# A change to a kernel

A Trainium2 kernel in Tile for eight cores. Each change is traced through the code before it is run; then its result is given, and at the end why.

## The inputs

From the reference program:

~~~python
kernel_name = 'mk_seq_postln_d1_jaxref_r4_b77ff8'
~~~

The reference program's inputs, by name, type and shape, before any split over the cores:

~~~text
L0_attn_x: bfloat16 [4, 1024, 256]
L0_attn_W_in: bfloat16 [256, 1160]
L0_attn_conv_w: bfloat16 [640, 4]
L0_attn_conv_b: bfloat16 [640]
L0_attn_dt_bias: bfloat16 [8]
L0_attn_A_log: bfloat16 [8]
L0_attn_D: bfloat16 [8]
L0_attn_norm_w: bfloat16 [512]
L0_attn_W_out: bfloat16 [512, 256]
L0_ffn_sg: bfloat16 [704, 256]
L0_ffn_su: bfloat16 [704, 256]
L0_ffn_sd: bfloat16 [256, 704]
L0_ffn_rg: bfloat16 [7, 704, 256]
L0_ffn_ru: bfloat16 [7, 704, 256]
L0_ffn_rd: bfloat16 [7, 256, 704]
L0_ffn_wr: bfloat16 [7, 256]
L0_ffn_rb: bfloat16 [7]
~~~

## The kernel

This version passes the check below. Lines that stand in the diff are not repeated here, as marked.

~~~python
import contextlib
# ... lines 2 to 7 stand in the diff
U32 = mybir.dt.uint32
ACT = mybir.ActivationFunctionType
ALU = mybir.AluOpType
GROUPS = [list(range(8))]
def input_shard_spec():
    return {}
def kernel(tc, ins, outs):
    nc = tc.nc
# ... lines 16 to 30 stand in the diff
            G.tensor_scalar(out=t[:], in0=src, scalar1=eps, scalar2=None, op0=ALU.add)
            G.tensor_tensor(out=dst[:], in0=t[:], in1=mhalf[:], op=ALU.pow)
        pid_sp = SP.partition_id()
        cw = cp.tile([128, 5, 4], BF, name="cw")
        SP.dma_start(out=cw[:], in_=ins["L0_attn_conv_w"][:, :].rearrange("(t p) k -> p t k", p=128))
        xt = bp.tile([128, 4, 256], BF, name="xt")
        SP.dma_start(out=xt[:], in_=x_d[bass.ds(pid_sp * 512, 512), :].rearrange("(c p) d -> p c d", p=128))
        W = bp.tile([128, 2, 1160], BF, name="W")
        SP.dma_start(out=W[:], in_=ins["L0_attn_W_in"][:, :].rearrange("(k p) n -> p k n", p=128))
        hal = cp.tile([128, 256], BF, name="hal")
        V.memset(hal[:], 0.0)
        hb = (pid_sp // 2) * 1024 + (pid_sp % 2) * 509
        SP.dma_start(out=hal[0:3, :], in_=x_d[bass.ds(hb, 3), :])
        pidi = cp.tile([128, 1], U32, name="pidi")
        S.dma_start(out=pidi[:], in_=nc.partition_id_tensor[:, :].partition_broadcast(128))
        alog = cp.tile([128, 8], BF, name="alog")
        S.dma_start(out=alog[:], in_=ins["L0_attn_A_log"][:].partition_broadcast(128))
        dtb8 = cp.tile([128, 8], BF, name="dtb8")
# ... lines 49 to 55 stand in the diff
        V.memset(cbr[:], 0.0)
        SP.dma_start(out=cbr[0:1, :], in_=ins["L0_attn_conv_b"][:].unsqueeze(0))
# ... lines 58 to 67 stand in the diff
        es = pid_sp % 7
        es_g = G.partition_id() % 7
        for nm, rt, sh in (("g", "L0_ffn_rg", "L0_ffn_sg"), ("u", "L0_ffn_ru", "L0_ffn_su")):
            a = eflat[:, noff:noff + 1536].rearrange("p (t h) -> p t h", t=6)
            b = eflat[:, noff + 1536:noff + 3072].rearrange("p (t h) -> p t h", t=6)
            noff += 3072
            ra = ins[rt][bass.ds(es, 1), :, :].squeeze(0)
            SP.dma_start(out=a[:, 0:5, :], in_=ra[0:640, :].rearrange("(t p) h -> p t h", p=128))
            G.dma_start(out=a[0:64, 5, :], in_=ins[rt][bass.ds(es_g, 1), :, :].squeeze(0)[640:704, :])
            rs_ = ins[sh]
            SP.dma_start(out=b[:, 0:5, :], in_=rs_[0:640, :].rearrange("(t p) h -> p t h", p=128))
            G.dma_start(out=b[0:64, 5, :], in_=rs_[640:704, :])
            own[nm] = (a, b)
        da = eflat[:, noff:noff + 1536].rearrange("p (k i) -> p k i", k=2)
        db = eflat[:, noff + 1536:noff + 3072].rearrange("p (k i) -> p k i", k=2)
        SP.dma_start(out=da[:, :, 0:704], in_=ins["L0_ffn_rd"][bass.ds(es, 1), :, :].squeeze(0).rearrange("(k p) i -> p k i", p=128))
# ... lines 84 to 98 stand in the diff
        G.affine_select(out=e127[:], in_=e127[:], pattern=[[0, 128]], base=-127, channel_multiplier=1, compare_op=ALU.is_equal, fill=0.0)
        maskt = cp.tile([128, 4, 128], BF, name="maskt")
        G.memset(maskt[:], 0.0)
        G.affine_select(out=maskt[:], in_=maskt[:], pattern=[[0, 4], [1, 128]], base=0, channel_multiplier=-1, compare_op=ALU.is_ge, fill=-1e38)
        hio3 = cp.tile([128, 8, 128], BF, name="hio")
        hio = hio3[:]
        G.iota(hio, pattern=[[1, 8], [0, 128]], base=0, channel_multiplier=0, allow_small_or_imprecise_dtypes=True)
        pio = cp.tile([128, 1], I32, name="pio")
        G.iota(pio[:], pattern=[[0, 1]], base=0, channel_multiplier=1)
        pb = cp.tile([128, 4], I32, name="pb")
        V.tensor_scalar(out=pb[:, 0:1], in0=pio[:], scalar1=7, scalar2=None, op0=ALU.bitwise_and)
        V.tensor_scalar(out=pb[:, 1:2], in0=pio[:], scalar1=3, scalar2=3, op0=ALU.arith_shift_right, op1=ALU.bitwise_and)
        V.tensor_scalar(out=pb[:, 2:3], in0=pio[:], scalar1=5, scalar2=None, op0=ALU.arith_shift_right)
        V.tensor_scalar(out=pb[:, 3:4], in0=pidi[:].bitcast(I32), scalar1=1, scalar2=None, op0=ALU.bitwise_and)
        pf = cp.tile([128, 4], F32, name="pf")
        V.tensor_copy(out=pf[:], in_=pb[:])
        pidf = cp.tile([128, 1], F32, name="pidf")
        V.tensor_copy(out=pidf[:], in_=pidi[:].bitcast(I32))
        rm = cp.tile([128, 4], F32, name="rm")
        chm = cp.tile([128, 4], F32, name="chm")
        for r in range(4):
            V.tensor_scalar(out=rm[:, r:r + 1], in0=pf[:, 1:2], scalar1=float(r), scalar2=None, op0=ALU.is_equal)
            V.tensor_scalar(out=chm[:, r:r + 1], in0=pf[:, 2:3], scalar1=float(r), scalar2=None, op0=ALU.is_equal)
        mE = cp.tile([128, 1], F32, name="mE")
        V.tensor_add(out=mE[:], in0=rm[:, 0:1], in1=rm[:, 2:3])
        mO = cp.tile([128, 1], F32, name="mO")
        V.tensor_add(out=mO[:], in0=rm[:, 1:2], in1=rm[:, 3:4])
        m01 = cp.tile([128, 1], F32, name="m01")
        V.tensor_add(out=m01[:], in0=rm[:, 0:1], in1=rm[:, 1:2])
        m23 = cp.tile([128, 1], F32, name="m23")
        V.tensor_scalar(out=m23[:], in0=m01[:], scalar1=-1.0, scalar2=1.0, op0=ALU.mult, op1=ALU.add)
        nm23 = cp.tile([128, 1], F32, name="nm23")
        V.tensor_scalar(out=nm23[:], in0=m23[:], scalar1=-1.0, scalar2=None, op0=ALU.mult)
        delta = cp.tile([128, 8, 128], BF, name="delta")
        V.tensor_scalar(out=delta[:], in0=hio, scalar1=pf[:, 0:1], scalar2=None, op0=ALU.is_equal)
        d8 = cp.tile([128, 8], F32, name="d8")
        V.tensor_copy(out=d8[:].unsqueeze(2), in_=delta[:, :, 0:1])
        t8 = cp.tile([128, 8], F32, name="t8")
        dtb = cp.tile([128, 1], F32, name="dtb")
        V.tensor_tensor(out=t8[:], in0=d8[:], in1=dtb8[:], op=ALU.mult)
        V.reduce_sum(out=dtb[:], in_=t8[:], axis=mybir.AxisListType.X)
        t8b = cp.tile([128, 8], F32, name="t8b")
        alg = cp.tile([128, 1], F32, name="alg")
        V.tensor_tensor(out=t8b[:], in0=d8[:], in1=alog[:], op=ALU.mult)
        V.reduce_sum(out=alg[:], in_=t8b[:], axis=mybir.AxisListType.X)
        eA = cp.tile([128, 1], F32, name="eA")
        S.preload_act_table_set("natural_log_exp_and_others")
        S.activation(out=eA[:], in_=alg[:], func=ACT.Exp)
        negA = cp.tile([128, 1], F32, name="negA")
        V.tensor_scalar(out=negA[:], in0=eA[:], scalar1=-1.0, scalar2=None, op0=ALU.mult)
        D8f = cp.tile([128, 8], F32, name="D8f")
        V.tensor_copy(out=D8f[:], in_=D8[:])
        dd_ = cp.tile([128, 8, 128], BF, name="ddiag")
        for h in range(8):
            V.tensor_scalar(out=dd_[:, h, :], in0=idb[:], scalar1=D8f[:, h:h + 1], scalar2=None, op0=ALU.mult)
        is7 = cp.tile([128, 1], F32, name="is7")
        V.tensor_scalar(out=is7[:], in0=pidf[:], scalar1=7.0, scalar2=None, op0=ALU.is_equal)
        n7 = cp.tile([128, 1], F32, name="n7")
        V.tensor_scalar(out=n7[:], in0=is7[:], scalar1=-1.0, scalar2=1.0, op0=ALU.mult, op1=ALU.add)
        idA = cp.tile([128, 128], BF, name="idA")
# ... lines 159 to 164 stand in the diff
        for k in range(4):
            for t in range(4):
                T.matmul(cps[k][:, t * 128:(t + 1) * 128], lhsT=cw[:, t, k:k + 1].to_broadcast([128, 128]), rhs=idb[:], start=True, stop=True)
            S.activation(out=cwb[:, k, 0:512], in_=cps[k][:], func=ACT.Copy)
        c4 = mm_ps(name="cw4")
        for k in range(4):
            T.matmul(c4[:, k * 128:(k + 1) * 128], lhsT=cw[:, 4, k:k + 1].to_broadcast([128, 128]), rhs=idb[:], start=True, stop=True)
        S.activation(out=cwb[:, :, 512:640], in_=c4[:].rearrange("p (k c) -> p k c", k=4), func=ACT.Copy)
        Wk = pre[:, 0:5120].rearrange("p (t k c) -> p t k c", t=2, k=4)
        for kt in range(2):
            for k in range(4):
                V.tensor_tensor(out=Wk[:, kt, k, :], in0=W[:, kt, 512:1152], in1=cwb[:, k, :], op=ALU.mult)
        Wdt = cp.tile([128, 2, 4, 8], BF, name="Wdt")
        for kt in range(2):
            V.tensor_copy(out=Wdt[:, kt], in_=W[:, kt, 1152:1160].unsqueeze(1).to_broadcast([128, 4, 8]))
        xT = bp.tile([128, 2, 516], BF, name="xT")
        hm = cp.tile([128, 256], BF, name="hm")
        V.tensor_scalar(out=hm[:], in0=hal[:], scalar1=pf[:, 3:4], scalar2=None, op0=ALU.mult)
        for kt in range(2):
            ps = tp_ps(name="xtp")
            for c in range(4):
                T.transpose(ps[:, c * 128:(c + 1) * 128], xt[:, c, kt * 128:(kt + 1) * 128], idb[:])
            V.tensor_copy(out=xT[:, kt, 3:515], in_=ps[:])
            ph = tp_ps(shape=(128, 128), name="htp")
            T.transpose(ph[:], hm[:, kt * 128:(kt + 1) * 128], idb[:])
            V.tensor_copy(out=xT[:, kt, 0:3], in_=ph[:, 0:3])
        pdt = mm_ps(shape=(128, 128), name="pdt")
        for c in range(4):
            for kt in range(2):
                T.matmul(pdt[32 * c:32 * c + 32, :], lhsT=Wdt[:, kt].rearrange("p r h -> p (r h)"), rhs=xT[:, kt, 3 + 128 * c:131 + 128 * c], start=(kt == 0), stop=(kt == 1))
        def ct(name, dt=F32):
            return cp.tile([128, 128], dt, name=name)
        av = ct("av")
        S.activation(out=av[:], in_=pdt[:], func=ACT.Abs, bias=dtb[:])
        vp = ct("vp")
        V.tensor_scalar(out=vp[:], in0=pdt[:], scalar1=dtb[:], scalar2=0.0, op0=ALU.add, op1=ALU.max)
        ee = ct("ee")
        S.activation(out=ee[:], in_=av[:], func=ACT.Exp, scale=-1.0)
        lnw = ct("lnw")
        S.activation(out=lnw[:], in_=ee[:], func=ACT.Ln, bias=1.0)
        dm = ct("dm")
        V.tensor_scalar(out=dm[:], in0=ee[:], scalar1=1.0, scalar2=-1.0, op0=ALU.add, op1=ALU.add)
        mk = ct("mk")
        V.tensor_scalar(out=mk[:], in0=dm[:], scalar1=0.0, scalar2=None, op0=ALU.is_equal)
        V.tensor_add(out=dm[:], in0=dm[:], in1=mk[:])
        rec = ct("rec")
        V.reciprocal(out=rec[:], in_=dm[:])
        V.tensor_mul(out=rec[:], in0=rec[:], in1=lnw[:])
        V.tensor_add(out=rec[:], in0=rec[:], in1=mk[:])
        V.tensor_mul(out=rec[:], in0=rec[:], in1=ee[:])
        dt = ct("dt")
        V.tensor_add(out=dt[:], in0=rec[:], in1=vp[:])
        aa = ct("aa")
        V.tensor_scalar(out=aa[:], in0=dt[:], scalar1=negA[:], scalar2=None, op0=ALU.mult)
        zero = ct("zero")
        V.memset(zero[:], 0.0)
        cum = ct("cum")
        V.tensor_tensor_scan(out=cum[:], data0=aa[:], data1=zero[:], initial=0.0, op0=ALU.add, op1=ALU.min)
        hi = ct("hi", BF)
        V.tensor_copy(out=hi[:], in_=cum[:])
        lo = ct("lo", BF)
        V.tensor_tensor(out=lo[:], in0=cum[:], in1=hi[:], op=ALU.subtract)
        pc = ct("pc", BF)
        V.tensor_scalar(out=pc[:], in0=hi[:], scalar1=mE[:], scalar2=None, op0=ALU.mult)
        V.scalar_tensor_tensor(out=pc[:], in0=lo[:], scalar=mO[:], in1=pc[:], op0=ALU.mult, op1=ALU.add)
        lh = ct("lh", BF)
        V.tensor_scalar(out=lh[:], in0=pc[:], scalar1=nm23[:], scalar2=m01[:], op0=ALU.mult, op1=ALU.add)
        vr = ct("vr", BF)
        V.tensor_scalar(out=vr[:], in0=pc[:], scalar1=m01[:], scalar2=m23[:], op0=ALU.mult, op1=ALU.add)
        lhc = cp.tile([128, 4, 128], BF, name="lhc")
        for c in range(4):
            V.tensor_scalar(out=lhc[:, c, :], in0=lh[:], scalar1=chm[:, c:c + 1], scalar2=None, op0=ALU.mult)
        rhD = cp.tile([128, 8, 128], BF, name="rhD")
        V.tensor_tensor(out=rhD[:], in0=delta[:], in1=vr[:].unsqueeze(1).to_broadcast([128, 8, 128]), op=ALU.mult)
        ec = ct("ec")
        S.activation(out=ec[:], in_=cum[:], func=ACT.Exp)
        dec = ct("dec")
        S.activation(out=dec[:], in_=cum[:], func=ACT.Exp, scale=-1.0, bias=cum[:, 127:128])
        V.tensor_mul(out=dec[:], in0=dec[:], in1=dt[:])
        t4 = ct("t4")
        V.tensor_scalar(out=t4[:], in0=ec[:], scalar1=rm[:, 0:1], scalar2=None, op0=ALU.mult)
        V.scalar_tensor_tensor(out=t4[:], in0=dt[:], scalar=rm[:, 1:2], in1=t4[:], op0=ALU.mult, op1=ALU.add)
        V.scalar_tensor_tensor(out=t4[:], in0=dec[:], scalar=rm[:, 2:3], in1=t4[:], op0=ALU.mult, op1=ALU.add)
        ptm = mm_ps(shape=(128, 128), name="ptm")
        T.transpose(ptm[:], t4[:], idf[:])
        tm = cp.tile([128, 4, 4, 8], F32, name="tm")
        V.tensor_copy(out=tm[:].rearrange("p c r h -> p (c r h)"), in_=ptm[:])
        pcd = mm_ps(shape=(128, 32), name="pcd")
        T.matmul(pcd[:].rearrange("p (c h) -> p c h", c=4), lhsT=e127[:], rhs=tm[:, :, 0, :], start=True, stop=True)
        cd = cp.tile([128, 4, 4], F32, name="cd")
        pcd3 = pcd[:].rearrange("p (c h) -> p c h", c=4)
        V.tensor_copy(out=cd[0:64], in_=pcd3[0:64, :, 0:4])
        V.tensor_copy(out=cd[64:128], in_=pcd3[64:128, :, 4:8])
        cpd = cp.tile([128, 4, 4], F32, name="cpd")
# ... lines 259 to 266 stand in the diff
            np_ = 128
            for (a, b, n) in blocks:
                kk, mp = a.shape[0], a.shape[1]
                np_ = min(np_, mp)
                T.matmul(ps[0:mp, off:off + n], lhsT=a, rhs=idA[0:kk, 0:n], start=True, stop=False)
                T.matmul(ps[0:mp, off:off + n], lhsT=b, rhs=idB[0:kk, 0:n], start=False, stop=True)
                off += n
            S.activation(out=dst, in_=ps[0:np_, 0:off], func=ACT.Copy)
        for kt in range(2):
            hs = slice(kt * 128, kt * 128 + 128)
            ga, gb = own["g"]
            ua, ub = own["u"]
            for j in (0, 2):
                wtrans(mgu[:, kt, 2 * j:2 * j + 4, :].rearrange("p a b -> p (a b)"),
                       [(ga[:, j, hs], gb[:, j, hs], 128), (ua[:, j, hs], ub[:, j, hs], 128),
                        (ga[:, j + 1, hs], gb[:, j + 1, hs], 128), (ua[:, j + 1, hs], ub[:, j + 1, hs], 128)])
            wtrans(mgu[:, kt, 8:11, :].rearrange("p a b -> p (a b)"),
                   [(ga[:, 4, hs], gb[:, 4, hs], 128), (ua[:, 4, hs], ub[:, 4, hs], 128),
                    (ga[0:64, 5, hs], gb[0:64, 5, hs], 64), (ua[0:64, 5, hs], ub[0:64, 5, hs], 64)])
        for j in (0, 2):
            wtrans(mdn[:, j:j + 2, :].rearrange("p a b -> p (a b)"),
                   [(da[:, k, i * 128:(i + 1) * 128], db[:, k, i * 128:(i + 1) * 128], 128) for i in (j, j + 1) for k in (0, 1)])
        wtrans(mdn[:, 4, :], [(da[:, k, 512:640], db[:, k, 512:640], 128) for k in (0, 1)])
        wtrans(mdn[0:64, 5, :], [(da[:, k, 640:704], db[:, k, 640:704], 128) for k in (0, 1)])
        hbuf = bp.tile([128, 256], BF, name="hbuf")
        G.memset(mdn[64:128, 5, :], 0.0)
        cc = stack.enter_context(tc.collective(replica_groups=GROUPS, shared_outs=[egu[:], edn[:], hall[:], oall[:]], sems=7))
        sg_, sd_, sh_, so_ = cc.sems[0], cc.sems[1], cc.sems[2], cc.sems[3:7]
        n0 = cc.remote_dma_broadcast_einops(egu[:], mgu[:].rearrange("p k a b -> p (k a b)"), remote_sem=sg_, repeat="R p f -> S p R f")
        n1 = cc.remote_dma_broadcast_einops(edn[:], mdn[:].rearrange("p a b -> p (a b)"), remote_sem=sd_, repeat="R p f -> S p R f")
        Ls = []
        for c in range(4):
            pd = d_ps()
            for hh in range(2):
                sl = slice(hh * 512, hh * 512 + 512)
                T.matmul(pd[:, sl], lhsT=lhc[:, c, :], rhs=rhD[:, 4 * hh:4 * hh + 4, :].rearrange("p a b -> p (a b)"), start=True, stop=False)
                T.matmul(pd[:, sl], lhsT=idb[:], rhs=maskt[:].rearrange("p a b -> p (a b)"), start=False, stop=True)
            L = bp.tile([128, 8, 128], BF, name=f"L{c}")
            lastL = S.activation(out=L[:].rearrange("p a b -> p (a b)"), in_=pd[:], func=ACT.Exp)
            Ls.append(L)
        zs = na[:, 0:2048].rearrange("p (c n) -> p c n", c=4)
        xs = na[:, 2048:4096].rearrange("p (c n) -> p c n", c=4)
        bcs = na[:, 4096:4608].rearrange("p (c n) -> p c n", c=4)
        bT = bp.tile([64, 4, 128], BF, name="bT")
        cT = na[:, 4608:5120].rearrange("p (c n) -> p c n", c=4)
        xdt = bp.tile([128, 4, 512], BF, name="xdt")
        xw = bp.tile([128, 4, 512], BF, name="xw")
        hl = na[:, 5120:7168].bitcast(F32).rearrange("p (c n) -> p c n", c=4)
        for c in range(4):
            pbc = mm_ps(shape=(128, 128), name="pbc")
            T.matmul(pbc[:], lhsT=onesb[:], rhs=cbr[:, 512:640], start=True, stop=False)
            px = mm_ps(name="px")
            T.matmul(px[:], lhsT=onesb[:], rhs=cbr[:, 0:512], start=True, stop=False)
            for k in range(4):
                for kt in range(2):
                    l = xT[:, kt, 128 * c + k:128 * c + k + 128]
                    last = (k == 3 and kt == 1)
                    T.matmul(px[:], lhsT=l, rhs=Wk[:, kt, k, 0:512], start=False, stop=last)
                    T.matmul(pbc[:], lhsT=l, rhs=Wk[:, kt, k, 512:640], start=False, stop=last)
            with tc.issue_after(lastL.ins):
                S.activation(out=bcs[:, c, :], in_=pbc[:], func=ACT.Silu)
                S.activation(out=xs[:, c, :], in_=px[:], func=ACT.Silu)
            pz = mm_ps(name="pz")
            for kt in range(2):
                T.matmul(pz[:], lhsT=xT[:, kt, 3 + 128 * c:131 + 128 * c], rhs=W[:, kt, 0:512], start=(kt == 0), stop=(kt == 1))
            with tc.issue_after(lastL.ins):
                S.activation(out=zs[:, c, :], in_=pz[:], func=ACT.Silu)
            pb_ = tp_ps(shape=(128, 128), name="bctp")
            T.transpose(pb_[:], bcs[:, c, :], idb[:])
            V.tensor_copy(out=bT[:, c, :], in_=pb_[0:64, :])
            V.tensor_copy(out=cT[0:64, c, :], in_=pb_[64:128, :])
            V.tensor_copy(out=cT[64:128, c, :], in_=pb_[64:128, :])
            x3 = xs[:, c, :].rearrange("p (h d) -> p h d", h=8)
            G.tensor_tensor(out=xw[:, c, :].rearrange("p (h d) -> p h d", h=8), in0=x3, in1=tm[:, c, 2, :].unsqueeze(2).to_broadcast([128, 8, 64]), op=ALU.mult)
            G.tensor_tensor(out=xdt[:, c, :].rearrange("p (h d) -> p h d", h=8), in0=x3, in1=tm[:, c, 1, :].unsqueeze(2).to_broadcast([128, 8, 64]), op=ALU.mult)
            pst = mm_ps(shape=(128, 256), name="pst")
            T.matmul(pst[0:64, :], lhsT=bcs[:, c, 0:64], rhs=xw[:, c, 0:256], start=True, stop=True)
            T.matmul(pst[64:128, :], lhsT=bcs[:, c, 0:64], rhs=xw[:, c, 256:512], start=True, stop=True)
            if c == 0:
                V.tensor_copy(out=hl[:, 1, :], in_=pst[:])
            else:
                hv = wp.tile([128, 256], F32, name="hv")
                V.tensor_tensor(out=hv[:].rearrange("p (h d) -> p h d", h=4), in0=hl[:, c, :].rearrange("p (h d) -> p h d", h=4), in1=cd[:, c, :].unsqueeze(2).to_broadcast([128, 4, 64]), op=ALU.mult)
                V.tensor_tensor(out=(hl[:, c + 1, :] if c < 3 else hbuf[:]), in0=hv[:], in1=pst[:], op=ALU.add)
        n2 = cc.remote_dma_broadcast_einops(hall[:], hbuf[:], remote_sem=sh_, repeat="R p f -> S p R f")
        cc.wait_inc(sh_, n2, acquire=[hall[:]])
        pys = []
        for c in range(4):
            pg = tp_ps(shape=(128, 128), dt=F32, name="pg")
            T.matmul(pg[:], lhsT=bT[:, c, :], rhs=cT[0:64, c, :], start=True, stop=True)
            gs = wp.tile([128, 128], BF, name="gs")
            V.tensor_copy(out=gs[:], in_=pg[:])
            M = Ls[c]
            V.tensor_tensor(out=M[:], in0=M[:], in1=gs[:].unsqueeze(1).to_broadcast([128, 8, 128]), op=ALU.mult)
            py = mm_ps(name=f"py{c}")
            for h in range(8):
                hsl = slice(h * 64, h * 64 + 64)
                T.matmul(py[:, hsl], lhsT=dd_[:, h, :], rhs=xs[:, c, hsl], start=(h == 0), stop=False, skip_group_check=True)
            for h in range(8):
                hsl = slice(h * 64, h * 64 + 64)
                T.matmul(py[:, hsl], lhsT=M[:, h, :], rhs=xdt[:, c, hsl], start=False, stop=False, skip_group_check=True)
            pys.append(py)
        pid_v = V.partition_id()
        hcs = na[:, 7168:8192].rearrange("p (c n) -> p c n", c=4)
        V.tensor_scalar(out=hcs[:, 0, :], in0=hall[:, bass.ds((pid_v // 2) * 2, 1), :].squeeze(1), scalar1=pf[:, 3:4], scalar2=None, op0=ALU.mult)
        for c in range(1, 4):
            hv2 = wp.tile([128, 256], F32, name="hv2")
            V.tensor_tensor(out=hv2[:].rearrange("p (h d) -> p h d", h=4), in0=hcs[:, 0, :].rearrange("p (h d) -> p h d", h=4), in1=cpd[:, c, :].unsqueeze(2).to_broadcast([128, 4, 64]), op=ALU.mult)
            V.tensor_tensor(out=hcs[:, c, :], in0=hv2[:], in1=hl[:, c, :], op=ALU.add)
        nwf = cp.tile([128, 4], F32, name="nwf")
        V.tensor_copy(out=nwf[:], in_=nw[:])
# ... lines 378 to 385 stand in the diff
            pyi = d_ps(shape=(128, 2, 512), name="pyi")
            for hh in range(2):
                T.matmul(pyi[:, hh, 0:256], lhsT=cT[64 * hh:64 * hh + 64, c, :], rhs=hcs[64 * hh:64 * hh + 64, c, :], start=True, stop=True)
            t1 = wp.tile([128, 512], BF, name="t1")
            V.tensor_tensor(out=t1[:].rearrange("p (a h d) -> p a h d", a=2, h=4), in0=pyi[:, :, 0:256].rearrange("p a (h d) -> p a h d", h=4),
                            in1=tm[:, c, 0, :].rearrange("p (a h) -> p a h", a=2).unsqueeze(3).to_broadcast([128, 2, 4, 64]), op=ALU.mult)
            T.matmul(py[:], lhsT=idb[:], rhs=t1[:], start=False, stop=True, skip_group_check=True)
            yz = wp.tile([128, 512], BF, name="yz")
            V.tensor_tensor(out=yz[:], in0=py[:], in1=zs[:, c, :], op=ALU.mult)
            ss = wp.tile([128, 1], F32, name="ss")
            sq = wp.tile([128, 512], BF, name="sq")
            S.activation(out=sq[:], in_=yz[:], func=ACT.Square, accum_out=ss[:])
            rs = wp.tile([128, 1], F32, name="rs")
            rsq(rs, ss[:], 512e-5)
            pyt = tp_ps(shape=(128, 4, 128), name="pyt")
            for k in range(4):
                T.transpose(pyt[:, k, :], yz[:, k * 128:(k + 1) * 128], idb[:])
            yT = wp.tile([128, 4, 128], BF, name="yT")
            V.tensor_copy(out=yT[:], in_=pyt[:])
            po = mm_ps(shape=(128, 256), name="po")
            for k in range(4):
                T.matmul(po[:], lhsT=yT[:, k, :], rhs=Wos[:, k, :], start=(k == 0), stop=(k == 3))
            r1 = wp.tile([128, 256], F32, name="r1")
            V.scalar_tensor_tensor(out=r1[:], in0=po[:], scalar=rs[:], in1=xt[:, c, :], op0=ALU.mult, op1=ALU.add)
            bs = wp.tile([128, 6], F32, name="bs")
            V.bn_stats(out=bs[:], in_=r1[:])
            mv = wp.tile([128, 2], F32, name="mv")
            V.bn_aggr(out=mv[:], in_=bs[:])
            rstd = wp.tile([128, 1], F32, name="rstd")
            rsq(rstd, mv[:, 1:2], 1e-5)
# ... lines 416 to 504 stand in the diff
~~~

## The check

Each version is built for the chip and then run in the instruction-level simulator with its race detector on. The run must end, and the outputs must be finite and agree with the reference within bounds. A version can fail by a data race, a semaphore race, a deadlock, NaN or inf, wrong values, a read of memory that it has not written, or a refusal by the build. The simulator fills memory that was never written with NaN and refuses most reads of bytes that still belong to an earlier tile. Tile gives a tile its slot at its first write; tiles of one tag take their slots in the order in which the code first writes them, while other ready work may be reordered; a deadlock over slots is found when the kernel is built.

## Change 1, to the kernel above

~~~diff
--- before.py
+++ after.py
@@ -2,6 +2,7 @@
 import concourse.bass as bass
 import concourse.tile as tile
 from concourse import mybir
+from concourse.dve_ops import TENSOR_MUL_SAT
 F32 = mybir.dt.float32
 BF = mybir.dt.bfloat16
 I32 = mybir.dt.int32
@@ -16,15 +17,18 @@
     V, S, G, T, SP = nc.vector, nc.scalar, nc.gpsimd, nc.tensor, nc.sync
     out = outs[0]
     x_d = ins["L0_attn_x"][:, :, :].flatten_outer_dims()
-    with contextlib.ExitStack() as stack, tc.sbuf_pool(name="const", bufs=1) as cp, tc.sbuf_pool(name="big", bufs=1) as bp, \
-            tc.sbuf_pool(name="work", bufs=2) as wp, tc.psum_pool(name="ps", bufs=1) as pp:
+    with tc.sbuf_pool(name="glob", bufs=1) as gp, tc.psum_pool(name="ps", bufs=1) as pp, contextlib.ExitStack() as stack:
+        mstack = contextlib.ExitStack()
+        cp = mstack.enter_context(tc.sbuf_pool(name="const", bufs=1))
+        bp = mstack.enter_context(tc.sbuf_pool(name="big", bufs=1))
+        wp = mstack.enter_context(tc.sbuf_pool(name="work", bufs=2))
         def mm_ps(shape=(128, 512), dt=F32, name="mm"):
             return pp.tile(list(shape), dt, name=name, tag="mm", bufs=4)
         def tp_ps(shape=(128, 512), dt=BF, name="tp"):
             return pp.tile(list(shape), dt, name=name, tag="tp", bufs=2)
         def d_ps(shape=(128, 1024), dt=F32, name="dps"):
             return pp.tile(list(shape), dt, name=name, tag="d", bufs=1)
-        mhalf = cp.tile([128, 1], F32, name="mhalf")
+        mhalf = gp.tile([128, 1], F32, name="mhalf")
         G.memset(mhalf[:], -0.5)
         def rsq(dst, src, eps):
             t = wp.tile([128, 1], F32, name="rsqt")
@@ -49,7 +53,7 @@
         S.dma_start(out=dtb8[:], in_=ins["L0_attn_dt_bias"][:].partition_broadcast(128))
         D8 = cp.tile([128, 8], BF, name="D8")
         S.dma_start(out=D8[:], in_=ins["L0_attn_D"][:].partition_broadcast(128))
-        rb8 = cp.tile([128, 8], BF, name="rb8")
+        rb8 = gp.tile([128, 8], BF, name="rb8")
         V.memset(rb8[:], -1e30)
         S.dma_start(out=rb8[:, 0:7], in_=ins["L0_ffn_rb"][:].partition_broadcast(128))
         cbr = cp.tile([128, 640], BF, name="cbr")
@@ -58,10 +62,10 @@
         nw = cp.tile([128, 4], BF, name="nw")
         SP.dma_start(out=nw[:], in_=ins["L0_attn_norm_w"][:].rearrange("(k p) -> p k", p=128))
         own = {}
-        egu = bp.tile([128, 8, 2816], BF, name="egu")
-        edn = bp.tile([128, 8, 1536], BF, name="edn")
-        hall = bp.tile([128, 8, 256], BF, name="hall")
-        oall = bp.tile([128, 8, 1024], BF, name="oall")
+        egu = gp.tile([128, 8, 2816], BF, name="egu")
+        edn = gp.tile([128, 8, 1536], BF, name="edn")
+        hall = gp.tile([128, 8, 256], BF, name="hall")
+        oall = gp.tile([128, 8, 1024], BF, name="oall")
         na = bp.tile([128, 9216], BF, name="na")
         eflat = na
         noff = 0
@@ -84,15 +88,15 @@
         SP.dma_start(out=db[:, :, 0:704], in_=ins["L0_ffn_sd"][:, :].rearrange("(k p) i -> p k i", p=128))
         Wo = bp.tile([128, 4, 256], BF, name="Wo")
         SP.dma_start(out=Wo[:], in_=ins["L0_attn_W_out"][:, :].rearrange("(k p) n -> p k n", p=128))
-        wr = cp.tile([128, 256], BF, name="wr")
+        wr = gp.tile([128, 256], BF, name="wr")
         V.memset(wr[:], 0.0)
         SP.dma_start(out=wr[0:7, :], in_=ins["L0_ffn_wr"][:, :])
-        idb = cp.tile([128, 128], BF, name="idb")
+        idb = gp.tile([128, 128], BF, name="idb")
         G.memset(idb[:], 1.0)
         G.affine_select(out=idb[:], in_=idb[:], pattern=[[-1, 128]], base=0, channel_multiplier=1, compare_op=ALU.is_equal, fill=0.0)
         idf = cp.tile([128, 128], F32, name="idf")
         V.tensor_copy(out=idf[:], in_=idb[:])
-        onesb = cp.tile([128, 128], BF, name="onesb")
+        onesb = gp.tile([128, 128], BF, name="onesb")
         V.memset(onesb[:], 1.0)
         e127 = cp.tile([128, 128], F32, name="e127")
         G.memset(e127[:], 1.0)
@@ -159,6 +163,15 @@
         V.tensor_scalar(out=idA[:], in0=idb[:], scalar1=n7[:], scalar2=None, op0=ALU.mult)
         idB = cp.tile([128, 128], BF, name="idB")
         V.tensor_scalar(out=idB[:], in0=idb[:], scalar1=is7[:], scalar2=None, op0=ALU.mult)
+        io16 = gp.tile([128, 1024], mybir.dt.float16, name="io16")
+        G.iota(io16[:], pattern=[[1, 1024]], base=0, channel_multiplier=0, allow_small_or_imprecise_dtypes=True)
+        tri = gp.tile([128, 128], BF, name="tri")
+        G.memset(tri[:], 1.0)
+        G.affine_select(out=tri[:], in_=tri[:], pattern=[[1, 128]], base=0, channel_multiplier=-1, compare_op=ALU.is_gt, fill=0.0)
+        z8 = gp.tile([128, 8], F32, name="z8")
+        G.memset(z8[:], 0.0)
+        iof = gp.tile([128, 8], F32, name="iof")
+        G.iota(iof[:], pattern=[[1, 8]], base=0, channel_multiplier=0, allow_small_or_imprecise_dtypes=True)
         pre = bp.tile([128, 7680], BF, name="pre")
         cwb = pre[:, 5120:7680].rearrange("p (k c) -> p k c", k=4)
         cps = [mm_ps(name=f"cw{k}") for k in range(4)]
@@ -259,8 +272,8 @@
         V.tensor_copy(out=cpd[:, 1, :], in_=cd[:, 0, :])
         V.tensor_mul(out=cpd[:, 2, :], in0=cpd[:, 1, :], in1=cd[:, 1, :])
         V.tensor_mul(out=cpd[:, 3, :], in0=cpd[:, 2, :], in1=cd[:, 2, :])
-        mgu = bp.tile([128, 2, 11, 128], BF, name="mgu")
-        mdn = bp.tile([128, 6, 256], BF, name="mdn")
+        mgu = gp.tile([128, 2, 11, 128], BF, name="mgu")
+        mdn = gp.tile([128, 6, 256], BF, name="mdn")
         def wtrans(dst, blocks):
             ps = mm_ps(name="wtp")
             off = 0
@@ -378,8 +391,8 @@
         Wos = Wo
         for k in range(4):
             V.tensor_scalar(out=Wos[:, k, :], in0=Wo[:, k, :], scalar1=nwf[:, k:k + 1], scalar2=512 ** 0.5, op0=ALU.mult, op1=ALU.mult)
-        x1f = bp.tile([128, 4, 256], F32, name="x1f")
-        x1b = xw[:, 0:2, :].rearrange("p a b -> p (a b)").rearrange("p (c n) -> p c n", c=4)
+        x1f = gp.tile([128, 4, 256], F32, name="x1f")
+        x1b = gp.tile([128, 4, 256], BF, name="x1b")
         x1l = xw[:, 2:4, :].rearrange("p a b -> p (a b)").rearrange("p (c n) -> p c n", c=4)
         for c in range(4):
             py = pys[c]
@@ -416,89 +429,187 @@
             V.tensor_scalar(out=x1f[:, c, :], in0=r1[:], scalar1=mv[:, 0:1], scalar2=rstd[:], op0=ALU.subtract, op1=ALU.mult)
             V.tensor_copy(out=x1b[:, c, :], in_=x1f[:, c, :])
             V.tensor_tensor(out=x1l[:, c, :], in0=x1f[:, c, :], in1=x1b[:, c, :], op=ALU.subtract)
-        wf = W[:].rearrange("p k n -> p (k n)")
-        x1T = wf[:, 0:1024].rearrange("p (k n) -> p k n", k=2)
-        x1lT = wf[:, 1024:2048].rearrange("p (k n) -> p k n", k=2)
+        wrT = cp.tile([128, 2, 8], BF, name="wrT")
+        for kt in range(2):
+            ps = tp_ps(shape=(128, 128), name="wrtp")
+            T.transpose(ps[:], wr[:, kt * 128:(kt + 1) * 128], idb[:])
+            V.tensor_copy(out=wrT[:, kt, :], in_=ps[:, 0:8])
+        x1T = gp.tile([128, 2, 512], BF, name="x1T")
+        x1lT = W[:].rearrange("p k n -> p (k n)")[:, 0:1024].rearrange("p (k n) -> p k n", k=2)
         for c in range(4):
             for (src, dst) in ((x1b, x1T), (x1l, x1lT)):
                 ps = tp_ps(shape=(128, 2, 128), name="x1tp")
                 for kt in range(2):
                     T.transpose(ps[:, kt, :], src[:, c, kt * 128:(kt + 1) * 128], idb[:])
                 V.tensor_copy(out=dst[:, :, c * 128:(c + 1) * 128], in_=ps[:])
-        wrT = cp.tile([128, 2, 8], BF, name="wrT")
-        for kt in range(2):
-            ps = tp_ps(shape=(128, 128), name="wrtp")
-            T.transpose(ps[:], wr[:, kt * 128:(kt + 1) * 128], idb[:])
-            V.tensor_copy(out=wrT[:, kt, :], in_=ps[:, 0:8])
-        iof = cp.tile([128, 8], F32, name="iof")
-        G.iota(iof[:], pattern=[[1, 8]], base=0, channel_multiplier=0, allow_small_or_imprecise_dtypes=True)
-        Wt = cp.tile([128, 4, 8], F32, name="Wt")
-        for c in range(4):
-            pl = tp_ps(shape=(128, 8), dt=F32, name="pl")
+        pl = tp_ps(shape=(128, 4, 8), dt=F32, name="pl")
+        for c in range(4):
             for n, src in enumerate((x1T, x1lT)):
                 for kt in range(2):
-                    T.matmul(pl[:], lhsT=src[:, kt, c * 128:(c + 1) * 128], rhs=wrT[:, kt, :], start=(n == 0 and kt == 0), stop=(n == 1 and kt == 1))
-            lg = wp.tile([128, 8], F32, name="lg")
-            V.tensor_tensor(out=lg[:], in0=pl[:], in1=rb8[:], op=ALU.add)
-            mx = wp.tile([128, 8], F32, name="mx")
-            V.max(out=mx[:], in_=lg[:])
-            mi = wp.tile([128, 8], U32, name="mi")
-            V.max_index(out=mi[:], in_max=mx[:], in_values=lg[:])
-            mif = wp.tile([128, 2], F32, name="mif")
-            V.tensor_copy(out=mif[:], in_=mi[:, 0:2])
-            w2 = wp.tile([128, 4], F32, name="w2")
-            V.tensor_tensor(out=w2[:, 0:1], in0=mx[:, 0:1], in1=mx[:, 1:2], op=ALU.subtract)
-            with tc.issue_after(lastL.ins):
-                S.activation(out=w2[:, 1:2], in_=w2[:, 0:1], func=ACT.Tanh, scale=0.5)
-            V.tensor_scalar(out=w2[:, 2:3], in0=w2[:, 1:2], scalar1=0.5, scalar2=0.5, op0=ALU.mult, op1=ALU.add)
-            V.tensor_scalar(out=w2[:, 3:4], in0=w2[:, 1:2], scalar1=-0.5, scalar2=0.5, op0=ALU.mult, op1=ALU.add)
-            a1 = wp.tile([128, 8], F32, name="a1")
-            V.tensor_scalar(out=a1[:], in0=iof[:], scalar1=mif[:, 0:1], scalar2=w2[:, 2:3], op0=ALU.is_equal, op1=ALU.mult)
-            a2 = wp.tile([128, 8], F32, name="a2")
-            V.tensor_scalar(out=a2[:], in0=iof[:], scalar1=mif[:, 1:2], scalar2=w2[:, 3:4], op0=ALU.is_equal, op1=ALU.mult)
-            V.tensor_tensor(out=Wt[:, c, :], in0=a1[:], in1=a2[:], op=ALU.add)
+                    T.matmul(pl[:, c, :], lhsT=src[:, kt, c * 128:(c + 1) * 128], rhs=wrT[:, kt, :], start=(n == 0 and kt == 0), stop=(n == 1 and kt == 1))
+        lg = gp.tile([128, 4, 8], F32, name="lg")
+        V.tensor_tensor(out=lg[:], in0=pl[:], in1=rb8[:].unsqueeze(1).to_broadcast([128, 4, 8]), op=ALU.add)
+        mstack.close()
+        ep = stack.enter_context(tc.sbuf_pool(name="moe", bufs=1))
+        wp = stack.enter_context(tc.sbuf_pool(name="work2", bufs=2))
         cc.wait_inc(sg_, n0, acquire=[egu[:]])
         cc.wait_inc(sd_, n1, acquire=[edn[:]])
-        acc = x1f
-        hT = None
-        for hb2, e in zip((0, 1) * 4, (7, 0, 1, 2, 3, 4, 5, 6)):
-            hT = pre[:, hb2 * 3072:hb2 * 3072 + 3072].rearrange("p (j n) -> p j n", j=6)
-            wg = egu[:, e, :].rearrange("p (k a b) -> p k a b", k=2, a=11)
+        gu = [egu[:, e, :].rearrange("p (k a b) -> p k a b", k=2, a=11) for e in range(8)]
+        dn = [edn[:, e, :].rearrange("p (a b) -> p a b", a=6) for e in range(8)]
+        hT = ep.tile([128, 6, 512], BF, name="hT")
+        wg = gu[7]
+        for j in range(6):
+            pgt = mm_ps(name="pgt")
+            for kt in range(2):
+                T.matmul(pgt[:], lhsT=wg[:, kt, 2 * j, :], rhs=x1T[:, kt, :], start=(kt == 0), stop=(kt == 1))
+            sg = wp.tile([128, 512], BF, name="sgs")
+            if j < 5:
+                put = mm_ps(name="put")
+                for kt in range(2):
+                    T.matmul(put[:], lhsT=wg[:, kt, 2 * j + 1, :], rhs=x1T[:, kt, :], start=(kt == 0), stop=(kt == 1))
+                S.activation(out=sg[:], in_=pgt[:], func=ACT.Silu)
+                V.tensor_tensor(out=hT[:, j, :], in0=sg[:], in1=put[:], op=ALU.mult)
+            else:
+                S.activation(out=sg[0:64, :], in_=pgt[0:64, :], func=ACT.Silu)
+                V.tensor_tensor(out=hT[0:64, 5, :], in0=sg[0:64, :], in1=pgt[64:128, :], op=ALU.mult)
+        B48 = [128, 4, 8]
+        mx = ep.tile([128, 4, 8], F32, name="mx")
+        mi = ep.tile([128, 4, 8], U32, name="mi")
+        with tc.high_priority():
+            for c in range(4):
+                V.max(out=mx[:, c, :], in_=lg[:, c, :])
+                V.max_index(out=mi[:, c, :], in_max=mx[:, c, :], in_values=lg[:, c, :])
+            mif = ep.tile([128, 4, 2], F32, name="mif")
+            V.tensor_copy(out=mif[:], in_=mi[:, :, 0:2])
+            ohs = []
+            for k in range(2):
+                oh = ep.tile([128, 4, 8], F32, name=f"oh{k}")
+                V.tensor_tensor(out=oh[:], in0=iof[:].unsqueeze(1).to_broadcast(B48), in1=mif[:, :, k:k + 1].to_broadcast(B48), op=ALU.is_equal)
+                ohs.append(oh)
+            mb = ep.tile([128, 4, 8], BF, name="mb")
+            V.tensor_tensor(out=mb[:], in0=ohs[0][:], in1=ohs[1][:], op=ALU.add)
+            pr = tp_ps(shape=(128, 5, 8), dt=F32, name="pr")
+            for c in range(5):
+                srcs = [(onesb, k) for k in range(min(c, 4))] + ([(tri, c)] if c < 4 else [])
+                for n, (l, k) in enumerate(srcs):
+                    T.matmul(pr[:, c, :], lhsT=l[:], rhs=mb[:, k, :], start=(n == 0), stop=(n == len(srcs) - 1))
+            rk = ep.tile([128, 5, 8], F32, name="rk")
+            V.tensor_copy(out=rk[:], in_=pr[:])
+            incl = ep.tile([128, 8], F32, name="incl")
+            V.tensor_tensor_scan(out=incl[:], data0=rk[:, 4, :], data1=z8[:], initial=0.0, op0=ALU.add, op1=ALU.add)
+            offs = ep.tile([128, 8], F32, name="offs")
+            V.tensor_tensor(out=offs[:], in0=incl[:], in1=rk[:, 4, :], op=ALU.subtract)
+            cI = ep.tile([1, 16], I32, name="cI")
+            V.tensor_scalar(out=cI[:, 0:8], in0=rk[0:1, 4, :], scalar1=1.0, scalar2=None, op0=ALU.max)
+            V.tensor_copy(out=cI[:, 8:16], in_=offs[0:1, :])
+            rke = ep.tile([128, 4, 8], F32, name="rke")
+            V.scalar_tensor_tensor(out=rke[:], in0=rk[:, 0:4, :], scalar=1.0, in1=mb[:], op0=ALU.add, op1=ALU.mult)
+            V.tensor_scalar(out=rke[:], in0=rke[:], scalar1=-1.0, scalar2=None, op0=ALU.add)
+            EN = [mybir.EngineType.PE, mybir.EngineType.Activation, mybir.EngineType.DVE]
+            nreg, oreg = [], []
+            for e in range(7):
+                nreg.append(nc.values_load(cI[0:1, e:e + 1], engines=EN, min_val=1, max_val=512, skip_runtime_bounds_check_because="a token count of 512 rows, floored at one"))
+                oreg.append(nc.values_load(cI[0:1, 8 + e:9 + e], engines=EN, min_val=0, max_val=1024, skip_runtime_bounds_check_because="a running sum of 1024 slots"))
+                for eng in (T, S, V):
+                    eng.move_shape([eng.shape_register(e)], [[(1, nreg[e])]])
+        Xe = ep.tile([128, 7, 2, 512], BF, name="Xe")
+        for e in range(7):
+            Pe = wp.tile([128, 4, 512], BF, name="Pe")
+            rv, rt, rs_ = V.shape_register(e), T.shape_register(e), S.shape_register(e)
+            for c in range(4):
+                V.tensor_scalar(out=Pe[:, c, :].shape_from_register(rv), in0=io16[:, 0:512].shape_from_register(rv), scalar1=rke[:, c, e:e + 1], scalar2=None, op0=ALU.is_equal)
+            for kt in range(2):
+                px = tp_ps(dt=F32, name="px")
+                for c in range(4):
+                    T.matmul(px[:].shape_from_register(rt), lhsT=x1b[:, c, kt * 128:(kt + 1) * 128], rhs=Pe[:, c, :].shape_from_register(rt), start=(c == 0), stop=(c == 3))
+                S.activation(out=Xe[:, e, kt, :].shape_from_register(rs_), in_=px[:].shape_from_register(rs_), func=ACT.Copy)
+        acc = d_ps(shape=(128, 4, 256), name="acc")
+        for c in range(4):
             for j in range(6):
+                kk = 128 if j < 5 else 64
+                T.matmul(acc[:, c, :], lhsT=hT[0:kk, j, c * 128:(c + 1) * 128], rhs=dn[7][0:kk, j, :], start=(c % 2 == 0 and j == 0), stop=False, skip_group_check=True)
+        st = ep.tile([128, 4, 8], F32, name="st")
+        V.tensor_tensor(out=st[:], in0=rk[:, 0:4, :], in1=offs[:].unsqueeze(1).to_broadcast(B48), op=ALU.add)
+        th = ep.tile([128, 4], F32, name="th")
+        V.tensor_tensor(out=th[:].unsqueeze(2), in0=mx[:, :, 0:1], in1=mx[:, :, 1:2], op=ALU.subtract)
+        S.activation(out=th[:], in_=th[:], func=ACT.Tanh, scale=0.5)
+        P12, dw = [], []
+        for k in range(2):
+            sk = ep.tile([128, 4, 8], F32, name=f"sk{k}")
+            V.tensor_tensor(out=sk[:], in0=st[:], in1=ohs[k][:], op=ALU.mult)
+            slot = ep.tile([128, 4], F32, name=f"slot{k}")
+            V.reduce_sum(out=slot[:], in_=sk[:], axis=mybir.AxisListType.X)
+            P = ep.tile([128, 4, 1024], BF, name=f"P{k}")
+            for c in range(4):
+                V.tensor_scalar(out=P[:, c, :], in0=io16[:], scalar1=slot[:, c:c + 1], scalar2=None, op0=ALU.is_equal)
+            P12.append(P)
+            wk = ep.tile([128, 4], F32, name=f"wk{k}")
+            V.tensor_scalar(out=wk[:], in0=th[:], scalar1=(0.5, -0.5)[k], scalar2=0.5, op0=ALU.mult, op1=ALU.add)
+            dk = ep.tile([128, 4, 128], BF, name=f"dw{k}")
+            for c in range(4):
+                V.tensor_scalar(out=dk[:, c, :], in0=idb[:], scalar1=wk[:, c:c + 1], scalar2=None, op0=ALU.mult)
+            dw.append(dk)
+        PT = ep.tile([128, 8, 512], BF, name="PT")
+        def combine(sl):
+            ps = tp_ps(dt=F32, name="ptp")
+            for c in range(4):
+                for k in range(2):
+                    T.matmul(ps[:, c * 128:(c + 1) * 128], lhsT=P12[k][:, c, sl * 128:sl * 128 + 128], rhs=dw[k][:, c, :], start=(k == 0), stop=(k == 1))
+            S.activation(out=PT[:, sl, :], in_=ps[:], func=ACT.Copy)
+        SW = 1536
+        YT = [ep.tile([128, SW], BF, name=f"YT{kt}") for kt in range(2)]
+        hTe = [ep.tile([128, 6, 512], BF, name=f"hTe{i}") for i in range(2)]
+        yd = [tp_ps(dt=F32, name=f"yd{kt}") for kt in range(2)]
+        for i in range(2):
+            G.memset(hTe[i][64:128, 5, :], 0.0)
+            V.memset(yd[i][:], 0.0)
+        for e in range(7):
+            rt, rs_, rv = T.shape_register(e), S.shape_register(e), V.shape_register(e)
+            h = hTe[e % 2]
+            for j in range(6):
+                bg = mm_ps(name="bg")
+                for kt in range(2):
+                    T.matmul(bg[:].shape_from_register(rt), lhsT=gu[e][:, kt, 2 * j, :], rhs=Xe[:, e, kt, :].shape_from_register(rt), start=(kt == 0), stop=(kt == 1))
                 if j < 5:
-                    pgt = mm_ps(name="pgt")
-                    put = mm_ps(name="put")
+                    bu = mm_ps(name="bu")
                     for kt in range(2):
-                        T.matmul(pgt[:], lhsT=wg[:, kt, 2 * j, :], rhs=x1T[:, kt, :], start=(kt == 0), stop=(kt == 1))
-                    for kt in range(2):
-                        T.matmul(put[:], lhsT=wg[:, kt, 2 * j + 1, :], rhs=x1T[:, kt, :], start=(kt == 0), stop=(kt == 1))
-                    sg = wp.tile([128, 512], BF, name="sg")
-                    S.activation(out=sg[:], in_=pgt[:], func=ACT.Silu)
-                    V.tensor_tensor(out=hT[:, j, :], in0=sg[:], in1=put[:], op=ALU.mult)
+                        T.matmul(bu[:].shape_from_register(rt), lhsT=gu[e][:, kt, 2 * j + 1, :], rhs=Xe[:, e, kt, :].shape_from_register(rt), start=(kt == 0), stop=(kt == 1))
+                    up, rows = bu[:], slice(0, 128)
                 else:
-                    pgt = mm_ps(name="pgt")
-                    for kt in range(2):
-                        T.matmul(pgt[:], lhsT=wg[:, kt, 10, :], rhs=x1T[:, kt, :], start=(kt == 0), stop=(kt == 1))
-                    sg = wp.tile([128, 512], BF, name="sg")
-                    S.activation(out=sg[0:64, :], in_=pgt[0:64, :], func=ACT.Silu)
-                    V.tensor_tensor(out=hT[0:64, 5, :], in0=sg[0:64, :], in1=pgt[64:128, :], op=ALU.mult)
-            wd = edn[:, e, :].rearrange("p (a b) -> p a b", a=6)
-            for c in range(4):
-                pyd = tp_ps(shape=(128, 256), dt=F32, name="pyd")
+                    up, rows = bg[64:128, :], slice(0, 64)
+                sg = wp.tile([128, 512], BF, name="sgd")
+                S.activation(out=sg[rows, :].shape_from_register(rs_), in_=bg[rows, :].shape_from_register(rs_), func=ACT.Silu)
+                V.custom_op(TENSOR_MUL_SAT, out=h[rows, j, :].shape_from_register(rv), in0=sg[rows, :].shape_from_register(rv), in1=up.shape_from_register(rv), s0=3.0e38, s1=-3.0e38)
+            for kt in range(2):
+                b = yd[kt]
                 for j in range(6):
-                    kk = 128 if j < 5 else 64
-                    T.matmul(pyd[:], lhsT=hT[0:kk, j, c * 128:(c + 1) * 128], rhs=wd[0:kk, j, :], start=(j == 0), stop=(j == 5))
-                V.scalar_tensor_tensor(out=acc[:, c, :], in0=pyd[:], scalar=(1.0 if e == 7 else Wt[:, c, e:e + 1]), in1=acc[:, c, :], op0=ALU.mult, op1=ALU.add)
-        ob = bp.tile([128, 4, 256], BF, name="ob")
+                    T.matmul(b[:].shape_from_register(rt), lhsT=dn[e][:, j, kt * 128:(kt + 1) * 128], rhs=h[:, j, :].shape_from_register(rt), start=(j == 0), stop=(j == 5))
+                if kt == 0:
+                    S.activation(out=YT[0][:, bass.ds(oreg[e], 512)], in_=b[:], func=ACT.Copy)
+                else:
+                    V.tensor_copy(out=YT[1][:, bass.ds(oreg[e], 512)], in_=b[:])
+        for sl in range(8):
+            combine(sl)
+        Ys = ep.tile([128, 8, 256], BF, name="Ys")
+        for sl in range(8):
+            ps = tp_ps(shape=(128, 2, 128), name="ytp")
+            for kt in range(2):
+                T.transpose(ps[:, kt, :], YT[kt][:, sl * 128:sl * 128 + 128], idb[:])
+            S.activation(out=Ys[:, sl, :], in_=ps[:].rearrange("p a b -> p (a b)"), func=ACT.Copy)
+        ob = ep.tile([128, 4, 256], BF, name="ob")
         ov = oall[:].rearrange("p r f -> p (r f)").rearrange("p (c r d) -> p c r d", c=4, r=8)
         for c in range(4):
+            for sl in range(8):
+                T.matmul(acc[:, c, :], lhsT=PT[:, sl, c * 128:(c + 1) * 128], rhs=Ys[:, sl, :], start=False, stop=(sl == 7), skip_group_check=True)
+            r2 = wp.tile([128, 256], F32, name="r2")
+            V.tensor_tensor(out=r2[:], in0=acc[:, c, :], in1=x1f[:, c, :], op=ALU.add)
             bs = wp.tile([128, 6], F32, name="bs")
-            V.bn_stats(out=bs[:], in_=acc[:, c, :])
+            V.bn_stats(out=bs[:], in_=r2[:])
             mv = wp.tile([128, 2], F32, name="mv")
             V.bn_aggr(out=mv[:], in_=bs[:])
             rstd = wp.tile([128, 1], F32, name="rstd")
             rsq(rstd, mv[:, 1:2], 1e-5)
-            V.tensor_scalar(out=ob[:, c, :], in0=acc[:, c, :], scalar1=mv[:, 0:1], scalar2=rstd[:], op0=ALU.subtract, op1=ALU.mult)
+            V.tensor_scalar(out=ob[:, c, :], in0=r2[:], scalar1=mv[:, 0:1], scalar2=rstd[:], op0=ALU.subtract, op1=ALU.mult)
             n3 = cc.remote_dma_broadcast_einops(ov[:, c], ob[:, c, :], remote_sem=so_[c], repeat="R p f -> S p R f")
             cc.wait_inc(so_[c], n3, acquire=[ov[:, c]])
             SP.dma_start(out=out[:, :, :].flatten_outer_dims().rearrange("(r c p) d -> c p r d", r=8, p=128)[c], in_=ov[:, c])
~~~

### Trace

1. The diff, hunk by hunk.
- Imports `TENSOR_MUL_SAT`.
- Adds a `glob` pool `gp`; `const`, `big` and `work` go on `mstack`; `stack` becomes the innermost context.
- `mhalf`, `rb8`, `egu`, `edn`, `hall`, `oall`, `wr`, `idb`, `onesb`, `mgu`, `mdn`, `x1f` move to `gp`.
- New constants: `io16`, `tri`, `z8`; `iof` moves to `gp`.
- `x1b` and `x1T` become own tiles; `x1lT` takes the first 1024 elements of `W`.
- Router: one `pl` of tag `tp`, one `lg`; then `mstack.close()` and pools `moe`, `work2`.
- Dense loop over eight experts becomes shared expert 7 plus routed experts over token counts held in shape registers.
- Output: `acc` in PSUM tag `d`, slot matrices `P12`, `PT`, `YT`, `Ys`.

2. Does SBUF fit while all first-phase pools are open? Bytes per partition, padded to 32:
- `gp`: 45056+24576+4096+16384 (shared) +5632+3072+4096+2048+2048 (`mgu`, `mdn`, `x1f`, `x1b`, `x1T`) +2048 (`io16`) +768+512+256 = 110592.
- `bp`: 2048+4640+18432+2048+15360+2080+512+8192+1024+4096+4096 = 62528.
- `cp`: about 24256, of which the `ct` tiles are 14×512+5×256.
- `wp`: 2×(6×1024+256+192) = 13184.

The sum is 210560. The Trainium skill gives about 208 KiB usable. It fits by about 2,200 bytes, provided nothing unseen takes room. After the close, `ep` needs about 74 KB and `work2` about 15 KB over 110592, which is loose.

3. Do the lifetimes across `mstack.close()` hold? Later reads name `idb`, `onesb`, `tri`, `io16`, `z8`, `iof`, `x1b`, `x1T`, `x1f`, `lg`, `mhalf`, `egu`, `edn`, `oall`: all `gp`. The broadcast sources `mgu` and `mdn` are in `gp` too. `rsq` looks up `wp` when called, so it gets `work2`. `wr`, `wrT`, `x1l` and `x1lT` end with `pl`. `hbuf` remains in `bp` and is a remote source; its release depends on its accessors, the broadcast included. The code waits `cc.wait_inc(sh_, n2...)` long before. How the send's local completion enters the release is not printed.

4. PSUM tags. `mm` 4 banks, `tp` 2, `d` 2: eight. `acc` is 4×256×4 = 4096 bytes, the two `d` banks, first written after the last `pyi` is read. `tp` in code order: `x1tp`, `pl`, `pr`, 14 `px`, `yd0`, `yd1`, then `ptp`, `ytp`. Can `yd` starve another `tp` tile? Both slots are held through e=6, but `combine(sl)` is called after that loop, and inside the loop only `mm` tiles are made. No cycle.

5. Written-bits. `acc`: `start=(c % 2 == 0 and j == 0)`. c=0 clears bank 0; c=1 finds its columns clear and overwrites; c=2 and c=3 repeat that in bank 1. The later `start=False` matmuls of `PT` add. `pr`, `pl` and `ptp` run their column groups one after another, so a clear never interrupts an open group.

6. Ranks. `tri` keeps j−p>0, so the matmul counts earlier tokens of the chunk and `onesb` adds earlier chunks. c=4 adds all four chunks: the totals. `rke` = (rank+1)·mb−1 gives rank or −1. `offs` is inclusive minus count. `rb8[:, 7]` is −1e30, so column 7 is never chosen. The totals sum to 2×512 = 1024. `io16` holds 0..1023 in fp16, all exact.

7. Does a zero count break anything? `cI` floors n at 1; that column of `Pe` is all zero, so the expert gives a zero at `offs`, overwritten by the next expert. For e=6 with zero count, `offs` is 1024, and 1024+512 = 1536 = `SW`: in bounds.

8. `YT` coverage. Each expert writes 512 columns from `oreg[e]`; e=0 starts at 0. The next starts n≤512 later, so there is no gap and each tail is overwritten. Last: `offs[6]` = 1024−n6 ≥ 512, so the write ends at 1024 or beyond. Slots 0..1023 are all written.

9. Is the tail of `b[:]` unwritten PSUM? The matmul writes only n columns and the copy reads 512. `V.memset(yd[i][:], 0.0)` writes all 512 first, and later tails hold an earlier expert's finite values. The matmul writes n with `start=True`; stale tails are copied, never accumulated. The memset is fp32, legal into PSUM.

10. Partial rows. `hTe` row block 5 is computed for 0:64 and zeroed for 64:128 by `G.memset`; `dn[e][64:128, 5]` carries the zeros of `mdn`. Thus the 128-row contraction is finite. `hT` uses `kk`=64 instead. `hTe` alternates by `e % 2`, ordered by tile dependencies. `Pe`, `px`, `Xe`, `bg`, `bu`, `h` are read with the same register length as they were written.

11. Operand legality. `TENSOR_MUL_SAT` takes `sg` in SBUF and `up` in PSUM, a single PSUM input. GpSimd touches SBUF only. Matmul N is at most 512. ScalarE copies `yd0`, VectorE `yd1`, in different banks. The semantics of `move_shape`, `values_load` and the ordering of shape registers are not printed; 14 values per engine on three engines is the open resource question.

12. Combine. `PT`[slot, token] = P·weight; w = 0.5±0.5·tanh(d/2), as before. `Ys`[slot, d] comes from transposing `YT`. `acc` = shared + routed, `r2` adds `x1f`: the old sum. The bf16 rounding of weights and `Y` is a fraction of a percent before a normalisation, and selection still uses the hi/lo `lg`.

13. Final waits. `so_[c]`, `n3`, `ov[:, c]` are unchanged; `ob` has separate chunk rows and is never reused.

14. Weighing. No step yields a certain fault. The riskiest new access is the fixed 512-wide copy of a partly written bank into `YT` at `oreg[e]`; `V.memset(yd[i][:], 0.0)` and `SW = 1536` close it. Residual risk sits in the margin of about 2,200 bytes, the registers and the release of `hbuf`. The forecast is a pass.

Verdict before the run: it passes the check (chance of passing: 70 in 100).

### Result

The version passed the check.

## Why change 1 passed

A near version read memory that it had not written, or went out of bounds:

~~~text
concourse.bass_interp.WorkerFailure: Worker process crashed during simulation: 1 (exit code 1), 2 (exit code 1), 3 (exit code 1), 4 (exit code 1), 5 (exit code 1), 6 (exit code 1), 7 (exit code 1), 8 (exit code 1)
Worker 1 raised RuntimeError: Attempt to read data for psum tensor yd_1487 (id: 116) accessed memory that's potentially conflicting with
- pgt_1063 (line 26, id: 88)
(The other workers' errors are in this exception's `raised`, and on stderr.)
~~~

From that version to this one:

~~~diff
--- before.py
+++ after.py
@@ -560,6 +560,8 @@
         YT = [ep.tile([128, SW], BF, name=f"YT{kt}") for kt in range(2)]
         hTe = [ep.tile([128, 6, 512], BF, name=f"hTe{i}") for i in range(2)]
+        yd = [tp_ps(dt=F32, name=f"yd{kt}") for kt in range(2)]
         for i in range(2):
             G.memset(hTe[i][64:128, 5, :], 0.0)
+            V.memset(yd[i][:], 0.0)
         for e in range(7):
             rt, rs_, rv = T.shape_register(e), S.shape_register(e), V.shape_register(e)
@@ -580,5 +582,5 @@
                 V.custom_op(TENSOR_MUL_SAT, out=h[rows, j, :].shape_from_register(rv), in0=sg[rows, :].shape_from_register(rv), in1=up.shape_from_register(rv), s0=3.0e38, s1=-3.0e38)
             for kt in range(2):
-                b = mm_ps(name="yd")
+                b = yd[kt]
                 for j in range(6):
                     T.matmul(b[:].shape_from_register(rt), lhsT=dn[e][:, j, kt * 128:(kt + 1) * 128], rhs=h[:, j, :].shape_from_register(rt), start=(j == 0), stop=(j == 5))
~~~

The riskiest place is the routed down projection. Its matmul writes `b[:].shape_from_register(rt)`, only the expert's count of columns, yet the copies into `YT` read `b[:]`, all 512.

In the near version `b = mm_ps(name="yd")` drew a fresh tile from the rotating `mm` tag each time. The columns beyond the count still belonged to an earlier owner of the bank, since the `bg` and `bu` tiles in between write only a count of columns too. The message names that owner: the read of `yd_1487` conflicts with `pgt_1063`, a gate tile of the shared expert. The deciding rule, a refused read of another tile's bytes, comes from the check's statement and the message.

Here `yd` is two tiles made before the loop, and `V.memset(yd[i][:], 0.0)` writes all 512 columns. Every later tail holds zeros or an earlier expert's values, so it is owned and finite.

A copied tail does no harm in `YT`. The next expert's write starts at most 512 columns on and covers it. The last write starts at 1024 minus its count and reaches at least 1024. At most it starts at 1024, ending at 1536, which is `SW`. The two tiles hold both `tp` slots, but the loop asks only for `mm`; `combine(sl)` follows it.

On a chip. No chip run of this version is shown, and a pass in the simulator leaves that open.

The trace in hindsight. The forecast was right. Step 9 decided it, with steps 4, 7 and 8 closing slots, bounds and coverage.

Step 3 is false in "The code waits `cc.wait_inc(sh_, n2...)` long before": that call executes nothing; later accesses of `hall` wait, and the count is of arrivals, not of this core's reads of `hbuf`.

Step 9's "later tails hold an earlier expert's finite values" is incomplete: columns no earlier expert reached still hold the memset's zeros.

The byte sums of step 2 recount to 210560, about 2,200 under about 212,800. Steps 2, 3 and 11 left doubts on unprinted lines or builder behaviour: space, the release of `hbuf`, the registers. The pass settles them for the build and the simulator only.

To carry over. When a matmul's width comes from a shape register but its PSUM tile is read at full width, check that the whole of that same tile was written first, and that every copied tail is overwritten or unused.
